# A change to a kernel

A Trainium2 kernel in Tile. Each change is traced through the code before it is run; then its result is given, and at the end why.

## The inputs

The reference program's inputs, by name, type and shape:

~~~text
L0_attn_x: float32 [4, 512, 256]
L0_attn_Wq_down: float32 [256, 48]
L0_attn_q_norm_w: float32 [48]
L0_attn_Wq_up: float32 [48, 2048]
L0_attn_Wq_rope: float32 [256, 1024]
L0_attn_Wkv_down: float32 [256, 64]
L0_attn_kv_norm_w: float32 [64]
L0_attn_Wk_up: float32 [64, 2048]
L0_attn_Wv_up: float32 [64, 2048]
L0_attn_Wk_rope: float32 [256, 1024]
L0_attn_Wout: float32 [2048, 256]
L0_ffn_gate_w: float32 [16, 256]
L0_ffn_W1: float32 [16, 176, 256]
L0_ffn_W2: float32 [16, 256, 176]
L0_ffn_W3: float32 [16, 176, 256]
L0_ffn_Ws1: float32 [352, 256]
L0_ffn_Ws2: float32 [256, 352]
L0_ffn_Ws3: float32 [352, 256]
L0_c: float32 [4, 256]
L0_wmod: float32 [256, 1536]
~~~

## The kernel

This version passes the check below. Parts that the changes do not touch are left out, as marked.

~~~python
from collections import deque
from contextlib import ExitStack
import numpy as np
import concourse.bass as bass
import concourse.tile as tile
from concourse import mybir
from concourse.bass import ts
from concourse.masks import make_identity
from concourse._compat import with_exitstack
F32 = mybir.dt.float32
I32 = mybir.dt.int32
AF = mybir.ActivationFunctionType
ALU = mybir.AluOpType
AX = mybir.AxisListType
PSUM = bass.MemoryType.PSUM
DRAM = bass.MemoryType.DRAM
P = 128
B, S, D = 4, 512, 256
NT = S // P
KD = D // P
H, HD, RD = 16, 128, 64
NPAIR = H // 2
DQ, DKV = 48, 64
E, I = 16, 176
NG, TOPG, TOPK = 4, 2, 4
SH = 2 * I
NB = B * NT
T = B * S
I2 = I - P
NFS = (SH + P - 1) // P
LASTS = SH - (NFS - 1) * P
CAP = T
XS = E * CAP + P
NTILE = (T * TOPK + E * (P - 1)) // P
EARLY = -((E * (P - 1) - (T - S) * TOPK) // P)
ROW = D + 2
NOWHERE = 1 << 20
LN_EPS = 1e-5
# ... lines 39 to 45 stand in the diff
SWAP = [i ^ 1 for i in range(32)]
@with_exitstack
def adaln_block(ctx: ExitStack, tc: tile.TileContext, a: dict):
    nc = tc.nc
    const = ctx.enter_context(tc.tile_pool(name="const", bufs=1))
    ident = const.tile([P, P], F32, name="ident")
    make_identity(nc, ident)
    x = const.tile([P, B * NT, D], F32, name="x")
    gw = const.tile([P, KD, E], F32, name="gw")
    before = const.tile([P, E, E], F32, name="before")
    tri = const.tile([P, P], F32, name="tri")
    ones = const.tile([P, P], F32, name="ones")
    kth = const.tile([P, TOPK, E], F32, name="kth")
    first = const.tile([P, E], F32, name="first")
    number = const.tile([P, 1], F32, name="number")
    dest = const.tile([P, NB, TOPK], I32, name="dest")
    modT = const.tile([P, 4, B], F32, name="modT")
    run = const.tile([P, E], F32, name="run")
    zero = const.tile([1, S], F32, name="zero")
    nc.vector.memset(zero, 0.0)
    half = const.tile([P, 2 * NT], F32, name="half")
    nc.vector.memset(half, -0.5)
    dram = ctx.enter_context(tc.tile_pool(name="dram", bufs=1, space=DRAM))
    xs = dram.tile([XS, ROW], F32, name="xs")
    ys = dram.tile([T * TOPK, D], F32, name="ys")
    modd = dram.tile([B, 4, D], F32, name="modd")
    h2d = dram.tile([B, P, KD, S], F32, name="h2d")
    tabs = [dram.tile([n, 2], I32, name=f"tab{i}") for i, n in enumerate((EARLY, NTILE - EARLY))]
    fill = const.tile([P, ROW], F32, name="fill")
    taken = const.tile([P, E], F32, name="taken")
    psum = ctx.enter_context(tc.tile_pool(name="psum", bufs=2, space=PSUM))
    one = ctx.enter_context(tc.tile_pool(name="one", bufs=1))
    mw0 = ctx.enter_context(tc.tile_pool(name="mw0", bufs=MW[0]))
    x_dram = a["x"].rearrange("b (t p) d -> p (b t) d", p=P)
# ... lines 80 to 109 stand in the diff
            si = s[:, t : t + 2].unsqueeze(3).to_broadcast(shape)
# ... lines 111 to 140 stand in the diff
                nc.tensor.matmul(
# ... lines 142 to 147 stand in the diff
            nc.vector.tensor_scalar(s, s, 1.0, None, ALU.add)
# ... lines 149 to 157 stand in the diff
            ms.rearrange("p t (g e) -> p t g e", g=NG),
# ... lines 159 to 165 stand in the diff
        nc.vector.tensor_copy(upto[:, 0, :], run)
        for t in range(NT):
            nc.vector.tensor_tensor(upto[:, t + 1, :], upto[:, t, :], sel[:, t, :], ALU.add)
        nc.vector.tensor_copy(run, upto[:, NT, :])
        yield
# ... lines 171 to 176 stand in the diff
        )
        nc.vector.tensor_tensor(sel, sel, s, ALU.mult)
        tot = one.tile([P, NT], F32, tag="tot", name=f"tot_{b}")
        nc.vector.tensor_reduce(tot, sel, AX.X, ALU.add)
        rt = one.tile([P, NT], F32, tag="rt", name=f"rt_{b}")
        nc.vector.reciprocal(rt, tot)
# ... lines 183 to 194 stand in the diff
            nc.vector.tensor_tensor(
# ... lines 196 to 226 stand in the diff
        ni = small("ni", E, I32)
        v.tensor_scalar(ni, pn, float(P - 1) if late else 0.0, None, ALU.add)
        v.tensor_scalar(ni, ni, 7, None, ALU.arith_shift_right)
        n = small("n", E)
        v.tensor_copy(n, ni)
        if late:
# ... lines 233 to 238 stand in the diff
        v.tensor_tensor(ends, starts, n, ALU.add)
        done = small("done", E + 1)
        v.memset(done[:, 0:1], 1.0)
# ... lines 242 to 247 stand in the diff
            v.tensor_tensor(starts, starts, taken, ALU.subtract)
        else:
            v.tensor_scalar(taken, starts, -1.0, float(EARLY), ALU.mult, ALU.add)
            v.tensor_scalar(taken, taken, 0.0, None, ALU.max)
            v.tensor_tensor(taken, taken, n, ALU.min)
# ... lines 253 to 258 stand in the diff
        v.tensor_scalar(er[:, 1:2], er[:, 1:2], float(E * CAP), None, ALU.min)
        v.tensor_scalar(er[:, 0:1], er[:, 0:1], float(E - 1), None, ALU.min)
        ei = small("ei", 2, I32)
# ... lines 262 to 269 stand in the diff
        rope = aw.tile([P, 2, S], F32, name="rope")
        wqk = aw.tile([DQ, NPAIR, P], F32, name="wqk")
# ... lines 272 to 297 stand in the diff
            for t, n in ((before, "before"), (tri, "tri"), (ones, "ones"), (kth, "kth"), (first, "first"), (number, "number"), (dest, "dest")):
                nc.sync.dma_start(t, a[n])
            nc.sync.dma_start(fill, a["fill"])
            n = XS // P
# ... lines 302 to 340 stand in the diff
                    nc.tensor.matmul(
                        pq[:, i, :], wq[:, g * NPAIR + i, :], wk[:, g * NPAIR + i, :],
                        start=True, stop=True,
                    )
                nc.vector.tensor_scalar(
# ... lines 346 to 378 stand in the diff
                    nc.tensor.matmul(
# ... lines 380 to 389 stand in the diff
            nc.vector.tensor_scalar(ss[:, 0, :], ss[:, 0, :], 1.0 / DKV, RMS_EPS, ALU.mult, ALU.add)
# ... lines 391 to 420 stand in the diff
                d["qb"][j] = big.tile([P, 2, S], F32, tag="qb", name=f"qb_{b}_{j}")
            w, dst = (wqr, d["qb"][j]) if which == "q" else (wkr, d["kb"][j % 2])
            pp = psum.tile([P, S], F32, tag="proj", name=f"pp{which}_{b}_{j}")
            for k in range(KD):
# ... lines 425 to 447 stand in the diff
                pc, d["qb"][j][:, s, ts(t, P)], d["kb"][j % 2][:, s, :], start=True, stop=True
            )
            nm = tmp.tile([P, 1], F32, tag="nm", name=f"nm_{n}", bufs=4)
            nc.vector.tensor_reduce(nm, pc, AX.X, ALU.max, negate=True)
# ... lines 452 to 461 stand in the diff
            for t in range(NT):
                nc.tensor.transpose(pt[:, ts(t, P)], d["es"][s, t][:, ts(k, P)], ident)
            et = tmp.tile([P, S], F32, tag="et", name=f"et_{b}_{j}_{s}_{k}", bufs=8)
            if vector:
                nc.vector.tensor_copy(et, pt)
            else:
                nc.scalar.copy(et, pt)
            d["et"][s, k] = et
        def values(b, j, ks):
            d = st[b]
            if ks[0] == 0:
                d["cx"] = psum.tile([P, S], F32, tag="proj", name=f"cx_{b}_{j}")
            cx = d["cx"]
            for k in ks:
                for s in range(2):
                    nc.tensor.matmul(
# ... lines 478 to 486 stand in the diff
                d["po"] = [
                    psum.tile([P, 2, D], F32, tag=f"po{t2}", bufs=1, name=f"po_{b}_{t2}")
                    for t2 in range(NT // 2)
                ]
                for po in d["po"]:
                    nc.tensor.matmul(
                        po.rearrange("p t d -> p (t d)"), zero[:, 0:P], zero, start=True, stop=False
                    )
            for t in range(NT):
                nc.tensor.matmul(
# ... lines 497 to 565 stand in the diff
        late = int(i >= EARLY)
        at = i - EARLY * late
        _, (e, r) = nc.values_load_multi_w_load_instructions(
            tabs[late][at : at + 1, :], engines=[mybir.EngineType.SP], min_val=0, max_val=E * CAP,
            skip_runtime_bounds_check_because="both are clamped where they are computed",
        )
        e = nc.s_assert_within(
            e, 0, E - 1, skip_runtime_bounds_check_because="clamped where it is computed"
        )
        pool = mw0 if i % sum(MW) < MW[0] else mw
        we = pool.tile([P, KD * 2 * I + D], F32, tag="we", name=f"we_{i}")
        nc.sync.dma_start(we, a["we"][bass.ds(e, 1)].rearrange("o p n -> p (o n)"))
        wl = pool.tile([I2, D], F32, tag="wl", name=f"wl_{i}")
        nc.sync.dma_start(wl, a["wl"][bass.ds(e, 1)].rearrange("o p n -> p (o n)"))
        xt = pool.tile([P, ROW], F32, tag="xt", name=f"xt_{i}")
        d = nc.sync.dma_start(xt, xs[bass.ds(r, P), :])
        if not late:
            tc.declare_no_dep(d.ins, group="late", reason="the last batch's rows come behind these")
        return xt, we, wl
    def turn(xt, i):
        px = psum.tile([P, KD, P], F32, tag="st", bufs=4, name=f"px_{i}")
        for k in range(KD):
            nc.tensor.transpose(px[:, k, :], xt[:, ts(k, P)], ident)
        xT = mt.tile([P, KD, P], F32, tag="xT", name=f"xT_{i}", bufs=3)
        nc.vector.tensor_copy(xT, px)
        return xT
    def hidden(i, xT, we):
        ph = psum.tile([P, 2 * I], F32, tag="proj", name=f"ph_{i}")
        for k in range(KD):
            nc.tensor.matmul(
                ph, xT[:, k, :], we[:, k * 2 * I : (k + 1) * 2 * I],
                start=(k == 0), stop=(k == KD - 1),
# ... lines 598 to 600 left out
        nc.vector.tensor_tensor(g, g, ph[:, I:], ALU.mult)
        return g
    def back(i, g):
        pg = psum.tile([P, 2, P], F32, tag="st", bufs=4, name=f"pgT_{i}")
        nc.tensor.transpose(pg[:, 0, :], g[:, 0:P], ident)
        nc.tensor.transpose(pg[0:I2, 1, :], g[:, P:], ident)
        gT = mt.tile([P, 2, P], F32, tag="gT", name=f"gT_{i}")
        nc.scalar.copy(gT[:, 0, :], pg[:, 0, :])
        nc.vector.tensor_copy(gT[0:I2, 1, :], pg[0:I2, 1, :])
        return gT
    def output(i, gT, xt, we, wl):
        py = psum.tile([P, D], F32, tag=f"po{i % 2}", bufs=1, name=f"py_{i}")
        nc.tensor.matmul(py, gT[:, 0, :], we[:, KD * 2 * I :], start=True, stop=False)
        nc.tensor.matmul(py, gT[0:I2, 1, :], wl, start=False, stop=True)
        y = mt.tile([P, D], F32, tag="y", name=f"y_{i}", bufs=12)
        nc.scalar.activation(y, py, AF.Copy, scale=xt[:, D : D + 1])
        s = nc.gpsimd.indirect_dma_start(
            out=ys[:, :],
            out_offset=bass.IndirectOffsetOnAxis(ap=xt[:, D + 1 : D + 2].bitcast(I32), axis=0),
            in_=y, in_offset=None, bounds_check=T * TOPK - 1, oob_is_err=False,
        )
        tc.declare_no_dep(s.ins, group="out", reason="each row is written once")
        tc.add_to_no_dep_group("out", s.ins)
    loaded, turned, g = {}, {}, {}
    last = route(B - 1)
    for i in range(-2, NTILE):
        if i + 2 < NTILE:
            loaded[i + 2] = load(i + 2)
            turned[i + 2] = turn(loaded[i + 2][0], i + 2)
        if i >= 0:
            gT = back(i, g.pop(i))
        if 0 <= i + 1 < NTILE:
# ... lines 633 to 644 stand in the diff
    ws2 = mt.tile([P, NFS, D], F32, name="ws2", bufs=1)
    nc.sync.dma_start(ws2[:, 0 : NFS - 1, :], a["ws2"][0 : (NFS - 1) * P, :].rearrange("(f p) d -> p f d", p=P))
    nc.sync.dma_start(ws2[0:LASTS, NFS - 1, :], a["ws2"][(NFS - 1) * P : SH, :])
    gb = mt.tile([P, B, D], F32, name="gb", bufs=1)
    nc.sync.dma_start(gb, modd[:, 3, :].unsqueeze(0).to_broadcast([P, B, D]))
    h2T = {}
    for b in range(B):
        h2T[b] = mt.tile([P, KD, S], F32, name=f"h2_{b}", bufs=1)
        nc.sync.dma_start(h2T[b], h2d[b])
    def combine(t):
        yt = mt.tile([P, TOPK, D], F32, tag="yt", name=f"yt_{t}", bufs=4)
        nc.sync.dma_start(
            yt, ys[t * P * TOPK : (t + 1) * P * TOPK, :].rearrange("(p k) d -> p k d", k=TOPK)
        )
        nc.vector.tensor_tensor(yt[:, 0:2, :], yt[:, 0:2, :], yt[:, 2:4, :], ALU.add)
        nc.gpsimd.tensor_tensor(yt[:, 0, :], yt[:, 0, :], yt[:, 1, :], ALU.add)
        nc.vector.tensor_tensor(yt[:, 0, :], yt[:, 0, :], gb[:, t // NT, :], ALU.mult)
        nc.gpsimd.tensor_tensor(x[:, t, :], x[:, t, :], yt[:, 0, :], ALU.add)
    def shared(b):
        gs = []
        for f in range(NFS):
            m = P if f < NFS - 1 else LASTS
            p = [psum.tile([P, S], F32, tag=("st", "proj")[i], bufs=(4, 2)[i], name=f"ps{i}_{b}_{f}") for i in range(2)]
            for i in range(2):
                for k in range(KD):
                    nc.tensor.matmul(
                        p[i][0:m, :], ws13[:, k, i * SH + f * P : i * SH + f * P + m], h2T[b][:, k, :],
                        start=(k == 0), stop=(k == KD - 1),
                    )
            g = mt.tile([P, S], F32, tag="sg", name=f"sg_{b}_{f}", bufs=6)
            nc.scalar.activation(g[0:m, :], p[0][0:m, :], AF.Silu)
            nc.vector.tensor_tensor(g[0:m, :], g[0:m, :], p[1][0:m, :], ALU.mult)
            gs.append(g)
        for t in range(NT):
            pz = psum.tile([P, D], F32, tag="st", bufs=4, name=f"pz_{b}_{t}")
            for f in range(NFS):
                m = P if f < NFS - 1 else LASTS
                nc.tensor.matmul(
                    pz, gs[f][0:m, ts(t, P)], ws2[0:m, f, :], start=(f == 0), stop=(f == NFS - 1)
                )
            z = mt.tile([P, D], F32, tag="z", name=f"z_{b}_{t}", bufs=4)
            nc.vector.tensor_tensor(z, pz, gb[:, b, :], ALU.mult)
# ... lines 687 to 701 left out
def kernel(**inputs):
# ... lines 703 to 709 left out
    fill = np.zeros((P, ROW), np.float32)
    fill[:, D + 1] = np.full(P, NOWHERE, np.int32).view(np.float32)
    token = np.arange(T, dtype=np.int32).reshape(NB, P).T
    arrays = {
# ... lines 714 to 718 left out
        "kvn": np.tile(v["L0_attn_kv_norm_w"], 2).reshape(P, 1),
# ... lines 720 to 753 left out
~~~

## The check

Each version is built for the chip and then run in the instruction-level simulator with its race detector on. The run must end, and the outputs must be finite and agree with the reference within bounds. A version can fail by a data race, a semaphore race, a deadlock, NaN or inf, wrong values, a read of memory that it has not written, or a refusal by the build. The simulator fills memory that was never written with NaN and refuses most reads of bytes that still belong to an earlier tile. Tile gives a tile its slot at its first write; tiles of one tag take their slots in the order in which the code first writes them, while other ready work may be reordered; a deadlock over slots is found when the kernel is built. The race detector takes semaphore waits and drains, with what follows from them, as order. Queue order serves between TensorE's matmuls and transposes, except in the row-tile case below; on another engine it does not order a compute instruction's write after an earlier compute instruction's read, whatever the distance. It also counts as data races, when nothing orders them, two engines on one PSUM bank and 32-partition quadrant, reads included; two matmuls from different row tiles of one tiling mode into one bank and quadrant; and two Pool instructions in which different Q7 cores both read or both write the same 16 partitions, the cores being counted from each operand's start partition. A wait on an engine's compute instruction covers its earlier compute instructions. Most reads of SBUF or PSUM bytes last written under another tensor's name are refused, padding included.

## Change 1, to the kernel above

~~~diff
--- before.py
+++ after.py
@@ -39,7 +39,9 @@
 RMS_EPS = 1e-6
 FLIPS = {1: ((0, 0), (0, 1), (0, 2)), 2: ((0, 3), (1, 0), (1, 1)), 5: ((1, 2), (1, 3))}
 VALUES = {6: (0, 1), 7: (2, 3)}
-ROUTE_AT = (0, 4, 5, 6, 12)
+SCALED_BY_ACT = (3, 4, 6, 7)
+DOWN_IN, ROUTE_IN = (0, 3), (1, 2, 6, 7)
+ROUTE_STEPS = 2
 MW = (3, 7)
 THETA = 10000.0
 SCALE = (HD + RD) ** -0.5
@@ -80,30 +82,35 @@
     out_dram = a["out"].rearrange("b (t p) d -> p (b t) d", p=P)
     def rsqrt(out, var, n):
         nc.gpsimd.tensor_tensor(out, var, half[:, 0:n], ALU.pow)
-    def norm(pool, b, name, tag):
+    def norm(pool, b, name, tag, out):
         st = pool.tile([P, NT, 6], F32, tag="st", name=f"st_{name}")
         mv = pool.tile([P, NT, 2], F32, tag="mv", name=f"mv_{name}")
         for t in range(NT):
             nc.vector.bn_stats(st[:, t, :], x[:, b * NT + t, :])
             nc.vector.bn_aggr(mv[:, t, :], st[:, t, :])
+            yield
         ve = pool.tile([P, NT], F32, tag="ve", name=f"ve_{name}")
         nc.vector.tensor_scalar(ve, mv[:, :, 1], LN_EPS, None, ALU.add)
         rs = pool.tile([P, NT], F32, tag="rs", name=f"rs_{name}")
         rsqrt(rs, ve, NT)
         xn = pool.tile([P, NT, D], F32, tag=tag, name=f"xn_{name}")
+        out.append(xn)
+        yield
         for t in range(NT):
             nc.vector.tensor_scalar(
                 xn[:, t, :], x[:, b * NT + t, :], mv[:, t, 0:1], rs[:, t : t + 1],
                 ALU.subtract, ALU.mult,
             )
-        return xn
+            if t % 2:
+                yield
     routed = {}
     rows = {}
     def spread(b):
         rows[b] = one.tile([P, 3, D], F32, tag="rows", name=f"rows_{b}", bufs=2)
         nc.sync.dma_start(rows[b], modd[b : b + 1, 0:3, :].to_broadcast([P, 3, D]))
-    def rank(name, s, n):
+    def rank(name, s, n, out):
         r = one.tile([P, NT, n], F32, tag="rk", name=f"rk_{name}")
+        out.append(r)
         for t in range(0, NT, 2):
             shape = [P, 2, n, n]
             sj = s[:, t : t + 2].unsqueeze(2).to_broadcast(shape)
@@ -111,30 +118,39 @@
             gr = one.tile(shape, F32, tag="gr", name=f"gr_{name}_{t}")
             eq = one.tile(shape, F32, tag="eq", name=f"eq_{name}_{t}")
             nc.vector.tensor_tensor(gr, sj, si, ALU.is_gt)
+            if n > NG:
+                yield
             nc.vector.tensor_tensor(eq, sj, si, ALU.is_equal)
+            if n > NG:
+                yield
             nc.vector.tensor_tensor(
                 eq, eq, before[:, 0:n, 0:n].unsqueeze(1).to_broadcast(shape), ALU.mult
             )
+            if n > NG:
+                yield
             nc.vector.tensor_tensor(gr, gr, eq, ALU.add)
+            if n > NG:
+                yield
             nc.vector.tensor_reduce(r[:, t : t + 2], gr, AX.X, ALU.add)
-        return r
+            yield
     def route(b):
-        xn = norm(one, b, f"f{b}", "xnf")
+        xn = []
+        yield from norm(one, b, f"f{b}", "xnf", xn)
+        xn = xn[0]
         h2T = one.tile([P, KD, S], F32, tag="h2T", name=f"h2T_{b}")
-        nc.gpsimd.tensor_tensor(
-            xn, xn, rows[b][:, 2, :].unsqueeze(1).to_broadcast([P, NT, D]), ALU.mult
-        )
         for t in range(NT):
+            nc.gpsimd.tensor_tensor(xn[:, t, :], xn[:, t, :], rows[b][:, 2, :], ALU.mult)
             nc.gpsimd.tensor_tensor(xn[:, t, :], xn[:, t, :], rows[b][:, 1, :], ALU.add)
-        yield
+        for _ in range(3):
+            yield
         for k in range(KD):
             pt = psum.tile([P, S], F32, tag="st", bufs=4, name=f"pf_{b}_{k}")
             for t in range(NT):
                 nc.tensor.transpose(pt[:, ts(t, P)], xn[:, t, ts(k, P)], ident)
+            yield
             nc.vector.tensor_copy(h2T[:, k, :], pt)
-            if k == KD - 1:
-                nc.sync.dma_start(h2d[b], h2T)
-            yield
+        nc.sync.dma_start(h2d[b], h2T)
+        yield
         pg = psum.tile([P, NT, E], F32, tag="st", bufs=4, name=f"pgate_{b}")
         for t in range(NT):
             for k in range(KD):
@@ -142,6 +158,7 @@
                     pg[:, t, :], h2T[:, k, ts(t, P)], gw[:, k, :],
                     start=(k == 0), stop=(k == KD - 1),
                 )
+        yield
         s = one.tile([P, NT, E], F32, tag="s", name=f"s_{b}")
         if b < B - 1:
             nc.scalar.activation(s, pg, AF.Exp, scale=-1.0)
@@ -149,9 +166,12 @@
             nc.vector.reciprocal(s, s)
         else:
             nc.scalar.activation(s, pg, AF.Sigmoid)
+        yield
         gs = one.tile([P, NT, NG], F32, tag="gs", name=f"gs_{b}")
         nc.vector.tensor_reduce(gs, s.rearrange("p t (g e) -> p t g e", g=NG), AX.X, ALU.max)
-        gm = rank(f"g{b}", gs, NG)
+        gm = []
+        yield from rank(f"g{b}", gs, NG, gm)
+        gm = gm[0]
         nc.vector.tensor_scalar(gm, gm, float(TOPG), None, ALU.is_lt)
         ms = one.tile([P, NT, E], F32, tag="ms", name=f"ms_{b}")
         nc.vector.tensor_tensor(
@@ -159,7 +179,9 @@
             s.rearrange("p t (g e) -> p t g e", g=NG),
             gm.unsqueeze(3).to_broadcast([P, NT, NG, E // NG]), ALU.mult,
         )
-        r = rank(f"e{b}", ms, E)
+        r = []
+        yield from rank(f"e{b}", ms, E, r)
+        r = r[0]
         sel = one.tile([P, NT, E], F32, tag="sel", name=f"sel_{b}")
         nc.vector.tensor_scalar(sel, r, float(TOPK), None, ALU.is_lt)
         upto = one.tile([P, NT + 1, E], F32, tag="upto", name=f"upto_{b}")
@@ -171,6 +193,7 @@
         pp = psum.tile([P, NT, E], F32, tag="st", bufs=4, name=f"ppos_{b}")
         nc.tensor.matmul(pp, tri, sel, start=True, stop=False)
         nc.tensor.matmul(pp, ones, upto[:, 0:NT, :], start=False, stop=True)
+        yield
         sv = one.tile([P, NT, 2, E], F32, tag="sv", name=f"sv_{b}")
         nc.vector.tensor_tensor(
             sv[:, :, 0, :], pp, first.unsqueeze(1).to_broadcast([P, NT, E]), ALU.add
@@ -183,12 +206,14 @@
         nc.vector.tensor_tensor(
             sv[:, :, 1, :], sel, rt.unsqueeze(2).to_broadcast([P, NT, E]), ALU.mult
         )
+        yield
         shape = [P, NT, TOPK, E]
         eq = one.tile(shape, F32, tag="eq", name=f"eqk_{b}")
         nc.vector.tensor_tensor(
             eq, r.unsqueeze(2).to_broadcast(shape), kth.unsqueeze(1).to_broadcast(shape),
             ALU.is_equal,
         )
+        yield
         sw = one.tile([P, 2, NT, TOPK], F32, tag="sw", name=f"sw_{b}")
         for i in range(2):
             m = one.tile(shape, F32, tag="gr", name=f"mk_{b}_{i}")
@@ -196,31 +221,35 @@
                 m, eq, sv[:, :, i, :].unsqueeze(2).to_broadcast(shape), ALU.mult
             )
             nc.vector.tensor_reduce(sw[:, i], m, AX.X, ALU.add)
+            yield
         si = one.tile([P, NT, TOPK], I32, tag="si", name=f"si_{b}", bufs=2)
         nc.vector.tensor_copy(si, sw[:, 0])
-        routed[b] = xn, sw, si
-    def dispatch(b, t):
-        xn, sw, si = routed[b]
-        h = one.tile([P, TOPK, ROW], F32, tag="hr", name=f"hr_{b}_{t}", bufs=2)
-        nc.vector.tensor_copy(
-            h[:, :, 0:D], xn[:, t, :].unsqueeze(1).to_broadcast([P, TOPK, D])
-        )
-        nc.vector.tensor_copy(h[:, :, D], sw[:, 1, t, :])
-        nc.vector.tensor_copy(h[:, :, D + 1].bitcast(I32), dest[:, b * NT + t, :])
-        for k in range(TOPK):
-            i = nc.gpsimd.indirect_dma_start(
-                out=xs[:, :],
-                out_offset=bass.IndirectOffsetOnAxis(ap=si[:, t, k : k + 1], axis=0),
-                in_=h[:, k, :], in_offset=None, bounds_check=XS - 1, oob_is_err=False,
+        for t in range(NT):
+            h = one.tile([P, TOPK, ROW], F32, tag="hr", name=f"hr_{b}_{t}", bufs=2)
+            nc.vector.tensor_copy(
+                h[:, :, 0:D], xn[:, t, :].unsqueeze(1).to_broadcast([P, TOPK, D])
             )
-            tc.declare_no_dep(i.ins, group="scatter", reason="each row is written once")
-            tc.add_to_no_dep_group("scatter", i.ins)
-            if b == B - 1:
-                tc.add_to_no_dep_group("late", i.ins)
+            nc.vector.tensor_copy(h[:, :, D], sw[:, 1, t, :])
+            nc.vector.tensor_copy(h[:, :, D + 1].bitcast(I32), dest[:, b * NT + t, :])
+            for k in range(TOPK):
+                i = nc.gpsimd.indirect_dma_start(
+                    out=xs[:, :],
+                    out_offset=bass.IndirectOffsetOnAxis(ap=si[:, t, k : k + 1], axis=0),
+                    in_=h[:, k, :], in_offset=None, bounds_check=XS - 1, oob_is_err=False,
+                )
+                tc.declare_no_dep(i.ins, group="scatter", reason="each row is written once")
+                tc.add_to_no_dep_group("scatter", i.ins)
+                if b == B - 1:
+                    tc.add_to_no_dep_group("late", i.ins)
+            for _ in range(3):
+                yield
+        if b >= B - 2:
+            yield from schedule(b - B + 2)
     def schedule(late):
         n_tiles = NTILE - EARLY if late else EARLY
         pn = psum.tile([P, E], F32, tag="st", bufs=4, name=f"pn_{late}")
         nc.tensor.matmul(pn, ones, run, start=True, stop=True)
+        yield
         def small(name, w, dt=F32):
             return one.tile([P, w], dt, tag=f"sch_{name}", name=f"{name}_{late}")
         v = nc.vector
@@ -233,6 +262,7 @@
             v.tensor_tensor(n, n, taken, ALU.subtract)
         m = one.tile([P, E, E], F32, tag="gr", name=f"m_{late}")
         v.tensor_tensor(m, before, n.unsqueeze(1).to_broadcast([P, E, E]), ALU.mult)
+        yield
         starts = small("starts", E)
         v.tensor_reduce(starts, m, AX.X, ALU.add)
         ends = small("ends", E)
@@ -242,6 +272,7 @@
         v.tensor_scalar(done[:, 1:], ends, number, None, ALU.is_le)
         er = small("er", 2)
         v.tensor_reduce(er[:, 0:1], done[:, 1:], AX.X, ALU.add)
+        yield
         its = small("its", E)
         v.tensor_tensor(its, done[:, 0:E], done[:, 1:], ALU.subtract)
         if late:
@@ -253,6 +284,7 @@
         v.tensor_tensor(its, its, starts, ALU.mult)
         past = small("past", 1)
         v.tensor_reduce(past, its, AX.X, ALU.add)
+        yield
         v.tensor_tensor(past, number, past, ALU.subtract)
         v.tensor_scalar(past, past, float(P), None, ALU.mult)
         v.scalar_tensor_tensor(er[:, 1:2], er[:, 0:1], float(CAP), past, ALU.mult, ALU.add)
@@ -262,8 +294,13 @@
         v.tensor_copy(ei, er)
         nc.sync.dma_start(tabs[late], ei[0:n_tiles, :])
     order = ExitStack()
+    order.enter_context(
+        tc.manual_schedule(engines={getattr(mybir.EngineType, e) for e in ("PE", "DVE", "Activation", "SP")})
+    )
     with ExitStack() as actx:
         aw = actx.enter_context(tc.tile_pool(name="aw", bufs=1))
+        big = actx.enter_context(tc.tile_pool(name="big", bufs=2))
+        tmp = actx.enter_context(tc.tile_pool(name="tmp", bufs=2))
         wdown = aw.tile([P, KD, DKV + DQ], F32, name="wdown")
         wqr = aw.tile([P, KD, H * RD], F32, name="wqr")
         wkr = aw.tile([P, KD, H * RD], F32, name="wkr")
@@ -272,26 +309,36 @@
         wvo = aw.tile([P, NPAIR, D], F32, name="wvo")
         qn = aw.tile([DQ, 1], F32, name="qn")
         kvn = aw.tile([P, 1], F32, name="kvn")
-        with tc.tile_pool(name="setup", bufs=1) as sp:
-            cT = sp.tile([P, KD, B], F32, name="cT")
-            wmod = sp.tile([P, KD, 6 * D], F32, name="wmod")
-            wq = sp.tile([P, H, DQ], F32, name="wq")
-            wk = sp.tile([P, H, DKV], F32, name="wk")
-            wv = sp.tile([P, H, DKV], F32, name="wv")
-            wo = sp.tile([P, H, D], F32, name="wo")
-            nc.sync.dma_start(cT, a["cT"].rearrange("(k p) b -> p k b", p=P))
-            nc.sync.dma_start(x[:, 0:NT, :], x_dram[:, 0:NT, :])
-            nc.scalar.dma_start(wmod, a["wmod"].rearrange("(k p) n -> p k n", p=P))
-            nc.sync.dma_start(wdown, a["wdown"].rearrange("(k p) n -> p k n", p=P))
-            nc.sync.dma_start(qn, a["qn"])
-            nc.sync.dma_start(kvn, a["kvn"])
-            nc.scalar.dma_start(wq, a["wqT"].rearrange("(h p) r -> p h r", p=P))
-            nc.scalar.dma_start(wk, a["wkT"].rearrange("(h p) r -> p h r", p=P))
-            nc.sync.dma_start(wqr, a["wqr"].rearrange("(k p) n -> p k n", p=P))
-            nc.sync.dma_start(wkr, a["wkr"].rearrange("(k p) n -> p k n", p=P))
-            nc.sync.dma_start(rope, a["rope"])
-            nc.scalar.dma_start(wv, a["wvT"].rearrange("(h p) r -> p h r", p=P))
-            nc.scalar.dma_start(wo, a["wo"].rearrange("(h p) d -> p h d", p=P))
+        cT = aw.tile([P, KD, B], F32, name="cT")
+        sc = aw.tile([P, KD, B], F32, name="sc")
+        wm = a["wmod"].rearrange("(k p) n -> p k n", p=P)
+        wmod = [one.tile([P, KD, 2 * D], F32, tag="xnf", name="wmod0")]
+        wq = one.tile([P, H, DQ], F32, tag="h2T", name="wq")
+        wk = big.tile([P, H, DKV], F32, tag="qb", name="wk")
+        wv = [tmp.tile([P, H // 2, DKV], F32, tag="e", name=f"wv{i}", bufs=12) for i in range(2)]
+        wo = [tmp.tile([P, 2, D], F32, tag="et", name=f"wo{i}", bufs=8) for i in range(NPAIR)]
+        nc.sync.dma_start(cT, a["cT"].rearrange("(k p) b -> p k b", p=P))
+        nc.sync.dma_start(x[:, 0:NT, :], x_dram[:, 0:NT, :])
+        nc.sync.dma_start(wmod[0], wm[:, :, 0 : 2 * D])
+        nc.sync.dma_start(wdown, a["wdown"].rearrange("(k p) n -> p k n", p=P))
+        nc.sync.dma_start(kvn, a["kvn"])
+        nc.sync.dma_start(qn, a["qn"])
+        nc.sync.dma_start(wqr, a["wqr"].rearrange("(k p) n -> p k n", p=P))
+        nc.sync.dma_start(wq, a["wqT"].rearrange("(h p) r -> p h r", p=P))
+        nc.sync.dma_start(wk, a["wkT"].rearrange("(h p) r -> p h r", p=P))
+        nc.sync.dma_start(rope, a["rope"])
+        nc.sync.dma_start(wkr, a["wkr"].rearrange("(k p) n -> p k n", p=P))
+        wvT = a["wvT"].rearrange("(h p) r -> p h r", p=P)
+        woT = a["wo"].rearrange("(h p) d -> p h d", p=P)
+        for i in range(2):
+            nc.sync.dma_start(wv[i], wvT[:, ts(i, H // 2), :])
+        for i in range(NPAIR):
+            nc.sync.dma_start(wo[i], woT[:, ts(i, 2), :])
+        nc.vector.memset(run, 0.0)
+        def rest():
+            for i in range(2):
+                wmod.append(big.tile([P, KD, 2 * D], F32, tag=f"kb{i}", name=f"wmod{i + 1}"))
+                nc.sync.dma_start(wmod[-1], wm[:, :, (2 + 2 * i) * D : (4 + 2 * i) * D])
             for b in range(1, B):
                 nc.sync.dma_start(x[:, ts(b, NT), :], x_dram[:, ts(b, NT), :])
             nc.sync.dma_start(gw, a["gw"].rearrange("(k p) n -> p k n", p=P))
@@ -302,39 +349,19 @@
             xsv = xs.rearrange("(p n) c -> p n c", p=P)
             for i in range(0, n, 32):
                 m = min(32, n - i)
-                nc.sync.dma_start(xsv[:, i : i + m, :], fill.unsqueeze(1).to_broadcast([P, m, ROW]))
-            nc.vector.memset(run, 0.0)
-            sc = sp.tile([P, KD, B], F32, name="sc")
+                nc.gpsimd.dma_start(xsv[:, i : i + m, :], fill.unsqueeze(1).to_broadcast([P, m, ROW]))
+        def modulate():
             nc.scalar.activation(sc, cT, AF.Silu)
             pm = psum.tile([P, 4, B], F32, tag="st", bufs=4, name="pm")
             for m in range(4):
                 for k in range(KD):
                     nc.tensor.matmul(
-                        pm[:, m, :], wmod[:, k, ts(m, P)], sc[:, k, :],
+                        pm[:, m, :], wmod[0][:, k, ts(m, P)], sc[:, k, :],
                         start=(k == 0), stop=(k == KD - 1),
                     )
             nc.vector.tensor_copy(modT, pm)
             nc.vector.tensor_scalar(modT[:, 2:4, :], modT[:, 2:4, :], 1.0, None, ALU.add)
-            def gate_floor(g, sign):
-                nc.vector.tensor_scalar(sign, g, 0.0, 2.0, ALU.is_ge, ALU.mult)
-                nc.vector.tensor_scalar(sign, sign, -1.0, None, ALU.add)
-                nc.vector.tensor_tensor(g, g, sign, ALU.mult)
-                nc.vector.scalar_tensor_tensor(g, g, 0.25, sign, ALU.max, ALU.mult)
-            mod = sp.tile([B, 4, D], F32, name="mod")
-            for i in range(2):
-                pg = psum.tile([B, 2, D], F32, tag="proj", name=f"pg_{i}")
-                for k in range(KD):
-                    nc.tensor.matmul(
-                        pg.rearrange("b i d -> b (i d)"), sc[:, k, :],
-                        wmod[:, k, (2 + 2 * i) * D : (4 + 2 * i) * D],
-                        start=(k == 0), stop=(k == KD - 1),
-                    )
-                nc.vector.tensor_copy(mod[:, 2 * i : 2 * i + 2, :], pg)
-            nc.vector.tensor_scalar(mod[:, 2], mod[:, 2], 1.0, None, ALU.add)
-            for i in (0, 3):
-                sgn = sp.tile([B, D], F32, tag="sgn", name=f"sgn_{i}")
-                gate_floor(mod[:, i], sgn)
-            nc.sync.dma_start(modd, mod)
+        def absorb():
             for g in range(2):
                 pq = psum.tile([DQ, NPAIR, DKV], F32, tag="st", bufs=4, name=f"pwqk_{g}")
                 for i in range(NPAIR):
@@ -346,33 +373,56 @@
                     wqk[:, ts(g, NPAIR // 2), :].rearrange("p j (i r) -> p (j i) r", i=2),
                     pq, qn, SCALE, ALU.mult, ALU.mult,
                 )
-            nc.gpsimd.tensor_scalar(wqr, wqr, SCALE, None, ALU.mult)
+        def gates():
             for g in range(NPAIR // 2):
-                pv = psum.tile([P, 2, D], F32, tag="proj", name=f"pwvo_{g}")
+                pv = psum.tile([P, 2, D], F32, tag="st", bufs=4, name=f"pwvo_{g}")
                 for i in range(2):
                     for s in range(2):
                         h = 4 * g + 2 * i + s
                         nc.tensor.matmul(
-                            pv[s * 64 : (s + 1) * 64, i, :], wv[:, h, :], wo[:, h, :],
-                            start=True, stop=True,
+                            pv[s * 64 : (s + 1) * 64, i, :], wv[h // NPAIR][:, h % NPAIR, :],
+                            wo[h // 2][:, h % 2, :], start=True, stop=True,
                         )
+                yield
                 nc.vector.tensor_scalar(wvo[:, ts(g, 2), :], pv, kvn, None, ALU.mult)
-        big = actx.enter_context(tc.tile_pool(name="big", bufs=2))
-        tmp = actx.enter_context(tc.tile_pool(name="tmp", bufs=2))
+            mod = one.tile([B, 4, D], F32, tag="h2T", name="mod")
+            for i in range(2):
+                pg = psum.tile([B, 2, D], F32, tag="st", bufs=4, name=f"pg_{i}")
+                for k in range(KD):
+                    nc.tensor.matmul(
+                        pg.rearrange("b i d -> b (i d)"), sc[:, k, :], wmod[1 + i][:, k, :],
+                        start=(k == 0), stop=(k == KD - 1),
+                    )
+                yield
+                nc.vector.tensor_copy(mod[:, 2 * i : 2 * i + 2, :], pg)
+            nc.vector.tensor_scalar(mod[:, 2], mod[:, 2], 1.0, None, ALU.add)
+            for i in (0, 3):
+                yield
+                g = mod[:, i]
+                sign = tmp.tile([B, D], F32, tag="sign", name=f"sign_{i}", bufs=1)
+                nc.vector.tensor_scalar(sign, g, 0.0, 2.0, ALU.is_ge, ALU.mult)
+                nc.vector.tensor_scalar(sign, sign, -1.0, None, ALU.add)
+                nc.vector.tensor_tensor(g, g, sign, ALU.mult)
+                nc.vector.scalar_tensor_tensor(g, g, 0.25, sign, ALU.max, ALU.mult)
+            nc.sync.dma_start(modd, mod)
         st = {}
         def down(b):
             hT = big.tile([P, KD, S], F32, tag="hT", name=f"hT_{b}")
-            xn = norm(one, b, f"a{b}", "xna")
-            yield
+            kb = [big.tile([P, 2, S], F32, tag=f"kb{i}", name=f"kb{i}_{b}") for i in range(2)]
+            d = st[b] = dict(hT=hT, kb=kb, qb={}, e={}, et={}, ctxT={})
+            xn = []
+            yield from norm(one, b, f"a{b}", "xna", xn)
+            xn = xn[0]
             for k in range(KD):
                 pt = psum.tile([P, S], F32, tag="st", bufs=4, name=f"pt_{b}_{k}")
                 for t in range(NT):
                     nc.tensor.transpose(pt[:, ts(t, P)], xn[:, t, ts(k, P)], ident)
+                yield
                 nc.vector.tensor_scalar(
                     hT[:, k, :], pt, modT[:, 2 + k, b : b + 1], modT[:, k, b : b + 1],
                     ALU.mult, ALU.add,
                 )
-                yield
+            yield
             pd = psum.tile([P, NT, DKV + DQ], F32, tag="st", bufs=4, name=f"pd_{b}")
             for t in range(NT):
                 for k in range(KD):
@@ -380,10 +430,12 @@
                         pd[:, t, :], hT[:, k, ts(t, P)], wdown[:, k, :],
                         start=(k == 0), stop=(k == KD - 1),
                     )
+            yield
             cr = one.tile([P, NT, DKV + DQ], F32, tag="cr", name=f"cr_{b}")
             nc.scalar.copy(cr, pd)
             sq = one.tile([P, NT, DKV + DQ], F32, tag="sq", name=f"sq_{b}")
             nc.vector.tensor_tensor(sq, cr, cr, ALU.mult)
+            yield
             ss = one.tile([P, 2, NT], F32, tag="ss", name=f"ss_{b}")
             nc.vector.tensor_reduce(ss[:, 0, :], sq[:, :, 0:DKV], AX.X, ALU.add)
             nc.vector.tensor_reduce(ss[:, 1, :], sq[:, :, DKV:], AX.X, ALU.add)
@@ -391,30 +443,32 @@
             nc.vector.tensor_scalar(ss[:, 1, :], ss[:, 1, :], 1.0 / DQ, RMS_EPS, ALU.mult, ALU.add)
             rr = one.tile([P, 2, NT], F32, tag="rr", name=f"rr_{b}")
             rsqrt(rr.rearrange("p c t -> p (c t)"), ss.rearrange("p c t -> p (c t)"), 2 * NT)
-            ckv = big.tile([P, NT, 2, DKV], F32, tag="ckv", name=f"ckv_{b}")
+            yield
+            ckv = d["ckv"] = big.tile([P, NT, 2, DKV], F32, tag="ckv", name=f"ckv_{b}")
             rk = rr[:, 0, :].unsqueeze(2).to_broadcast([P, NT, DKV])
             for i in range(2):
                 nc.vector.tensor_tensor(ckv[:, :, i, :], cr[:, :, 0:DKV], rk, ALU.mult)
+            yield
+            pk = psum.tile([P, S], F32, tag="st", bufs=4, name=f"pk_{b}")
+            for t in range(NT):
+                nc.tensor.transpose(pk[:, ts(t, P)], ckv[:, t].rearrange("p i r -> p (i r)"), ident)
             cq = one.tile([P, NT, DQ], F32, tag="cq", name=f"cq_{b}")
             nc.vector.tensor_tensor(
                 cq, cr[:, :, DKV:], rr[:, 1, :].unsqueeze(2).to_broadcast([P, NT, DQ]), ALU.mult
             )
             yield
-            pk = psum.tile([P, S], F32, tag="st", bufs=4, name=f"pk_{b}")
-            for t in range(NT):
-                nc.tensor.transpose(pk[:, ts(t, P)], ckv[:, t].rearrange("p i r -> p (i r)"), ident)
-            kb = [big.tile([P, 2, S], F32, tag=f"kb{i}", name=f"kb{i}_{b}") for i in range(2)]
-            for i in range(2):
-                for s in range(2):
-                    r = slice(s * 64, s * 64 + 64)
-                    nc.vector.tensor_scalar(kb[i][r, s, :], pk[r, :], kvn[r, :], None, ALU.mult)
-            yield
             pc = psum.tile([DQ, S], F32, tag="st", bufs=4, name=f"pc_{b}")
             for t in range(NT):
                 nc.tensor.transpose(pc[:, ts(t, P)], cq[:, t, :], ident)
-            cqT = big.tile([DQ, S], F32, tag="cqT", name=f"cqT_{b}")
+            for s in range(2):
+                r = slice(s * 64, s * 64 + 64)
+                nc.vector.tensor_scalar(kb[0][r, s, :], pk[r, :], kvn[r, :], None, ALU.mult)
+            yield
+            for s in range(2):
+                r = slice(s * 64, s * 64 + 64)
+                nc.scalar.activation(kb[1][r, s, :], pk[r, :], AF.Copy, scale=kvn[r, :])
+            cqT = d["cqT"] = big.tile([DQ, S], F32, tag="cqT", name=f"cqT_{b}")
             nc.scalar.copy(cqT, pc)
-            st[b] = dict(hT=hT, ckv=ckv, kb=kb, cqT=cqT, qb={}, e={}, et={}, ctxT={})
         def turned(b, j, which):
             d = st[b]
             if which == "q":
@@ -425,23 +479,28 @@
                 nc.tensor.matmul(
                     pp, w[:, k, ts(j, P)], d["hT"][:, k, :], start=(k == 0), stop=(k == KD - 1)
                 )
-            t1 = tmp.tile([P, S], F32, tag="t1", name=f"t1{which}_{b}_{j}")
-            t2 = tmp.tile([P, S], F32, tag="t2", name=f"t2{which}_{b}_{j}", bufs=1)
-            nc.vector.tensor_tensor(t1, pp, rope[:, 0, :], ALU.mult)
-            nc.vector.tensor_tensor(t2, pp, rope[:, 1, :], ALU.mult)
-            t3 = tmp.tile([P, S], F32, tag="t3", name=f"t3{which}_{b}_{j}", bufs=1)
-            nc.vector.stream_shuffle(t3, t2, SWAP)
-            nc.gpsimd.tensor_tensor(dst[0:64, 1, :], t1[0:64, :], t3[0:64, :], ALU.add)
-            nc.gpsimd.tensor_tensor(dst[64:128, 0, :], t1[64:128, :], t3[64:128, :], ALU.add)
+            def after():
+                t1 = tmp.tile([P, S], F32, tag="t1", name=f"t1{which}_{b}_{j}")
+                t2 = tmp.tile([P, S], F32, tag="t2", name=f"t2{which}_{b}_{j}", bufs=1)
+                nc.vector.tensor_tensor(t2, pp, rope[:, 1, :], ALU.mult)
+                t3 = tmp.tile([P, S], F32, tag="t3", name=f"t3{which}_{b}_{j}", bufs=1)
+                nc.vector.tensor_tensor(t1, pp, rope[:, 0, :], ALU.mult)
+                nc.vector.stream_shuffle(t3, t2, SWAP)
+                nc.gpsimd.tensor_tensor(dst[0:64, 1, :], t1[0:64, :], t3[0:64, :], ALU.add)
+                nc.gpsimd.tensor_tensor(dst[64:128, 0, :], t1[64:128, :], t3[64:128, :], ALU.add)
+            return after
         def absorbed(b, j):
             d = st[b]
             qb = d["qb"][j]
             pa = psum.tile([P, S], F32, tag="proj", name=f"pa_{b}_{j}")
             nc.tensor.matmul(pa, wqk[:, j, :], d["cqT"], start=True, stop=True)
-            nc.scalar.copy(qb[0:64, 0, :], pa[0:64, :])
-            nc.scalar.copy(qb[64:128, 1, :], pa[64:128, :])
-        def scores(b, j, s, t):
+            def after():
+                nc.scalar.copy(qb[0:64, 0, :], pa[0:64, :])
+                nc.scalar.copy(qb[64:128, 1, :], pa[64:128, :])
+            return after
+        def scores(b, j, slot):
             d = st[b]
+            s, t = divmod(slot, NT)
             n = f"{b}_{j}_{s}_{t}"
             pc = psum.tile([P, S], F32, tag="st", bufs=4, name=f"psc_{n}")
             nc.tensor.matmul(
@@ -452,10 +511,15 @@
             e = tmp.tile([P, S], F32, tag="e", name=f"e_{n}", bufs=12)
             den = tmp.tile([P, 1], F32, tag="den", name=f"den_{n}", bufs=4)
             nc.scalar.activation(e, pc, AF.Exp, bias=nm, accum_out=den)
-            rd = tmp.tile([P, 1], F32, tag="rd", name=f"rd_{n}", bufs=4)
-            nc.vector.reciprocal(rd, den)
-            nc.vector.tensor_scalar(e, e, rd, None, ALU.mult)
             d["e"][s, t] = e
+            def after():
+                rd = tmp.tile([P, 1], F32, tag="rd", name=f"rd_{n}", bufs=4)
+                nc.vector.reciprocal(rd, den)
+                if slot in SCALED_BY_ACT:
+                    nc.scalar.activation(e, e, AF.Copy, scale=rd)
+                else:
+                    nc.vector.tensor_scalar(e, e, rd, None, ALU.mult)
+            return after
         def flip(b, j, s, k, vector=False):
             d = st[b]
             pt = psum.tile([P, S], F32, tag="st", bufs=4, name=f"ptr_{b}_{j}_{s}_{k}")
@@ -478,9 +542,11 @@
                         cx[s * 64 : s * 64 + 64, :], d["ckv"][:, k, 0, :], d["et"][s, k],
                         start=(k == 0), stop=(k == NT - 1),
                     )
-            if ks[-1] == NT - 1:
-                d["ctxT"][j] = big.tile([P, S], F32, tag="ctxT", name=f"ctxT_{b}_{j}")
-                nc.vector.tensor_copy(d["ctxT"][j], cx)
+            def after():
+                if ks[-1] == NT - 1:
+                    d["ctxT"][j] = big.tile([P, S], F32, tag="ctxT", name=f"ctxT_{b}_{j}")
+                    nc.scalar.copy(d["ctxT"][j], cx)
+            return after
         def project(b, j):
             d = st[b]
             if j == 0:
@@ -497,69 +563,92 @@
                     d["po"][t // 2][:, t % 2, :], d["ctxT"][j][:, ts(t, P)], wvo[:, j, :],
                     start=False, stop=(j == NPAIR - 1 and t % 2 == 1),
                 )
-            if j == NPAIR - 1:
-                for t2 in range(NT // 2):
-                    o = one.tile([P, 2, D], F32, tag="o", name=f"o_{b}_{t2}", bufs=2)
-                    nc.vector.tensor_tensor(
-                        o, d["po"][t2], rows[b][:, 0, :].unsqueeze(1).to_broadcast([P, 2, D]), ALU.mult
-                    )
-                    xs = x[:, b * NT + 2 * t2 : b * NT + 2 * t2 + 2, :]
-                    nc.gpsimd.tensor_tensor(xs, xs, o, ALU.add)
-        def extra(b, j, slot):
-            if (j, slot) == (6, 0):
-                spread(b)
-            if b > 0:
-                if (j, slot) == (1, 1):
-                    steps["route"] = route(b - 1)
-                if (j, slot) in ((1, 1), (2, 1), (2, 2), (3, 1), (4, 1)):
-                    next(steps["route"], None)
-                if (j, slot) == (5, 1) and b == B - 1:
-                    schedule(0)
-                for t, at in enumerate(((5, 0), (5, 7), (6, 1), (6, 7))):
-                    if at == (j, slot):
-                        dispatch(b - 1, t)
-            if b + 1 < B:
-                if (j, slot) == (1, 2):
-                    steps["down"] = down(b + 1)
-                if slot == 2 and 1 <= j <= 6:
-                    next(steps["down"], None)
-        steps = {}
-        for _ in down(0):
+            def after():
+                if j == NPAIR - 1:
+                    for t2 in range(NT // 2):
+                        o = one.tile([P, 2, D], F32, tag="o", name=f"o_{b}_{t2}", bufs=2)
+                        nc.vector.tensor_tensor(
+                            o, d["po"][t2], rows[b][:, 0, :].unsqueeze(1).to_broadcast([P, 2, D]), ALU.mult
+                        )
+                        xs = x[:, b * NT + 2 * t2 : b * NT + 2 * t2 + 2, :]
+                        nc.gpsimd.tensor_tensor(xs, xs, o, ALU.add)
+            return after
+        steps = {"down": deque(), "route": deque()}
+        def step(kind):
+            q = steps[kind]
+            while q:
+                try:
+                    next(q[0])
+                    return
+                except StopIteration:
+                    q.popleft()
+        def step_all(kind):
+            while steps[kind]:
+                step(kind)
+        first_down = down(0)
+        for _ in range(7):
+            next(first_down)
+        modulate()
+        nc.gpsimd.tensor_scalar(wqr, wqr, SCALE, None, ALU.mult)
+        for _ in range(4):
+            next(first_down)
+        turned(0, 0, "q")()
+        absorb()
+        turned_k = turned(0, 0, "k")
+        for _ in first_down:
             pass
-        turned(0, 0, "q")
-        turned(0, 0, "k")
-        absorbed(0, 0)
+        turned_k()
+        absorbed(0, 0)()
+        rest()
+        steps["route"].append(gates())
         pairs = [(b, j) for b in range(B) for j in range(NPAIR)]
+        then_do = []
         for g, (b, j) in enumerate(pairs):
             prev = pairs[g - 1] if g else None
             then = pairs[g + 1] if g + 1 < len(pairs) else None
             for slot in range(2 * NT):
-                scores(b, j, slot // NT, slot % NT)
+                if (j, slot) == (0, 0) and b + 1 < B:
+                    steps["down"].append(down(b + 1))
+                if (j, slot) == (1, 1) and b:
+                    steps["route"].append(route(b - 1))
+                if (j, slot) == (6, 0):
+                    spread(b)
+                todo, then_do = then_do, [scores(b, j, slot)]
+                for f in todo:
+                    f()
                 if slot == 0 and g > 1:
-                    project(*pairs[g - 2])
+                    then_do.append(project(*pairs[g - 2]))
                 if prev is not None:
                     for s, k in FLIPS.get(slot, ()):
                         flip(*prev, s, k)
                     if slot in VALUES:
-                        values(*prev, VALUES[slot])
+                        then_do.append(values(*prev, VALUES[slot]))
                 if then is not None:
                     if slot == 3:
-                        turned(*then, "q")
+                        then_do.append(turned(*then, "q"))
                     if slot == 4:
-                        turned(*then, "k")
+                        then_do.append(turned(*then, "k"))
                     if slot == 5:
-                        absorbed(*then)
-                extra(b, j, slot)
+                        then_do.append(absorbed(*then))
+                if slot in DOWN_IN or j == 0:
+                    step("down" if steps["down"] else "route")
+                elif slot in ROUTE_IN:
+                    step("route")
+            if j == NPAIR - 2:
+                step_all("down")
             st[b]["es"] = st[b].pop("e")
             st[b]["e"] = {}
         prev = pairs[-1]
-        project(*pairs[-2])
+        for f in then_do:
+            f()
+        step_all("route")
+        project(*pairs[-2])()
         for k in range(NT):
             for s in range(2):
                 flip(*prev, s, k, s == 1)
             if k % 2:
-                values(*prev, (k - 1, k))
-        project(*prev)
+                values(*prev, (k - 1, k))()
+        project(*prev)()
     mw = ctx.enter_context(tc.tile_pool(name="mw", bufs=MW[1]))
     mt = ctx.enter_context(tc.tile_pool(name="mt", bufs=2))
     def load(i):
@@ -633,12 +722,9 @@
             g[i + 1] = hidden(i + 1, turned.pop(i + 1), loaded[i + 1][1])
         if i >= 0:
             output(i, gT, *loaded.pop(i))
-        if i in ROUTE_AT:
-            next(last, None)
-        if i - ROUTE_AT[-1] in (1, 3, 5, 7):
-            dispatch(B - 1, (i - ROUTE_AT[-1]) // 2)
-        if i == ROUTE_AT[-1] + 1:
-            schedule(1)
+        if i >= 0:
+            for _ in range(ROUTE_STEPS):
+                next(last, None)
     order.close()
     ws13 = mt.tile([P, KD, 2 * SH], F32, name="ws13", bufs=1)
     nc.sync.dma_start(ws13, a["ws13"].rearrange("(k p) n -> p k n", p=P))
~~~

### Trace

1. The hunks, in the diff's order.
 - Constants: `ROUTE_AT` goes; `SCALED_BY_ACT`, `DOWN_IN`, `ROUTE_IN`, `ROUTE_STEPS` come.
 - `norm`, `rank`: become generators that hand the result back through a list; tags st, mv, xnf/xna, rk, gr, eq.
 - `route`: more yields, per-t Pool multiply, dispatch folded in (hr, xs), `schedule` run from it for the last two batches; PSUM tag "st" (4 banks).
 - `schedule`: yields only.
 - `order`: `manual_schedule` over PE, DVE, Activation, SP.
 - Set-up: the pool `setup` goes. `wmod` moves to tags xnf, kb0, kb1; `wq` and `mod` to h2T; `wk` to qb; `wv` (2 tiles) to "e" (12); `wo` (8 tiles) to "et" (8). The fill of xs moves to the Pool queue.
 - `modulate`, `absorb`, `gates`: split from set-up; the pwvo and pg banks move from "proj" to "st".
 - `down`: more yields; kb[1] is written by ACT.
 - `turned`, `absorbed`, `scores`, `values`, `project`: the tail is returned as `after`, run one slot later.
 - Main loop: deques "down" and "route", `step`, `step_all`.
 - Tail: `next(last, None)` twice per i.

2. Sizes of the borrowed slots. wmod part: 2*512*4 = 4096 B, and xnf, kb0 and kb1 hold 4096. wq: 16*48*4 = 3072 in h2T's 4096. wk: 4096 in qb's 4096. wv: 8*64*4 = 2048 in e's 2048. wo: 2*256*4 = 2048 in et's 2048. mod: 4096. No tag grows.

3. PSUM total: st 4 + proj 2 + po0 + po1 = 8 banks, what the Trainium skill gives per partition. The largest st tile, pd, is 4*112*4 = 1792 B, and `pv` is 2048 B, so each fits one bank.

4. Steps of `down`. `norm` yields at t = 0..3 (4), after `out.append(xn)` (5), at t = 1 and 3 (6, 7). Step 8 transposes k=0; step 9 reads it and transposes k=1; step 10 reads `pt_b_1`; 11 does pd; 12 cr/sq; 13 rr; 14 ckv; 15 pk; 16 pc and kb[0]; 17 kb[1] and cqT. For batch 0, seven nexts stop before any read of `modT`, then `modulate()` writes it, and four more reach pd. `turned(0, 0, "q")` finds both halves of hT written. Closed by `for _ in range(7)`.

5. Do kb0 and kb1 come free for batch 1? kb0 has 2 slots: kb0_0 and wmod1. kb0_1 is first written in step 16 of down(1). Eight steps run at j=0, then two per pair (slots 0 and 3), so step 16 is j=4 slot 3. `gates` steps at slots 1, 2, 6, 7 of j=1 onward: steps 5 and 6, which issue the matmuls reading wmod[1] and wmod[2], fall in j=2. The order is good.

6. Is wvo written before `project(0, 0)` at g=2 slot 0? Gates step 2 (j=1 slot 2) writes wvo[:, 0:2]; steps 3 and 4 write up to 5; step 5 (j=2 slot 1) writes 6 and 7, needed by project(0,6) much later. In order, if the gates steps can run at all.

7. When does gates first run, against the tiles it must release? At j=0, `step("down" if steps["down"] else "route")` takes down on all eight slots, since down(1) was appended at slot 0 and has 17 steps. At j=1 slot 0, `DOWN_IN` takes down step 9. The first route step is j=1 slot 1, at the end of the slot.

8. What sits ahead of it in that slot? The order is `scores`, the earlier `after`s, then `for s, k in FLIPS.get(slot, ())`: slot 1 gives (0,0), (0,1), (0,2), with prev = (0,0). These are the first flips of the kernel. Each takes an st bank, transposes on PE, then allocates `et` with bufs=8 and runs `nc.scalar.copy(et, pt)`.

9. Is an et slot free? `wo = [tmp.tile([P, 2, D], F32, tag="et", name=f"wo{i}", bufs=8) for i in range(NPAIR)]` makes 8 tiles, all written by SP's DMAs during set-up. Their only reader is the matmul in `gates`, `wo[h // 2][:, h % 2, :]`. None is released before gates step 1. So all 8 slots are taken and the first flip's copy on ACT waits for pwvo_0, which frees wo0 and wo1.

10. Can PE get to pwvo_0? With written order on PE, it comes after the three flips' transposes and needs its own st bank. The st banks at that point:
 - `pt_1_1`, transposed in down step 9 at slot 0; its reader is step 10, at slot 3.
 - the psc of slots 0 and 1: their exps precede the flip copies on ACT, so both come free.
 - pt of flip (0,0), (0,1), (0,2): three banks, read only by the blocked ACT copies.

 That is 1 + 3 = 4 of 4. `pv` needs a fifth bank.

11. Can something else free a bank? The flip banks need ACT, whose next instruction is the copy waiting for an et slot. `pt_1_1` needs DVE's `tensor_scalar` into hT at slot 3. DVE first meets slot 2's `tensor_reduce(nm, pc, ...)`, whose matmul stands behind pwvo_0 on PE. SP reads neither the banks nor wo. The e slots at this time are 10 e tiles + 2 wv = 12, enough for slots 0 and 1, so ACT really does reach the copy. The cycle: PE waits for an st bank held by a flip; ACT's flip copy waits for an et slot held by wo; wo waits for PE's pwvo_0; DVE waits for PE.

12. Might reordering break the cycle? Before the change `order = ExitStack()` was empty and other ready work could move, so pwvo could have gone ahead. Now `tc.manual_schedule(engines={... "PE", "DVE", "Activation", "SP"})` covers every engine in the cycle. By its name it keeps the written order; how the builder treats it is not printed, and that is the one uncertain point. Order among tiles of one tag does not help either: `pv` is later in st than the flips.

13. The "proj" banks: pp of q (slot 3, read at 4), pp of k (4, read at 5), pa (5, read at 6), cx (6 to the next slot 0). Never more than 2 at once. po is read at g=8b+9 slot 1, before the next `project(b+1, 0)` at g=8b+10. Both close.

14. rows has 2 slots: rows_3 at b=3 (6,0) needs rows_1 free. Route(0) gets 28 steps in b=1 and finishes in b=2, where route(1) then starts and reads rows_1 around its step 8, long before. Closed.

15. The tail. EARLY = 33 and NTILE = 79. The first late load is called at i=31. Two steps per i from 0 to 30 give 62; route(3) has 49 yields (7+3+2+1+1+1+2+10+1+1+1+1+2+12+4), so 50 steps. tabs[1] is written before the load that reads it.

16. Weighing. Layout, sizes, the borrowed kb slots and the tail all close. The fault is in the order at j=1 slot 1: three flips need et slots that wo holds, ahead of the gates step that would free them, with `pt_1_1` in the fourth bank. It does not depend on timing if the four engines keep written order. The forecast is a deadlock over slots, found when the kernel is built, before any data could be judged.

Verdict before the run: it deadlocks (chance of passing: 14 in 100).

### Result

The version deadlocked.

~~~text
DeadlockException: Deadlock detected!
Tile et_0_0_0_0_475 (needed by I-476, InstTensorCopy from kernel.py::532) is waiting for a slot of tag 'et' of pool 'tmp' (bufs=8); all of that tag's slots are held by wo0_123, wo1_124, wo2_125, wo3_126, wo4_127, wo5_128, wo6_129, wo7_130.
Tile pwvo_0_491 (needed by I-492, InstMatmult from kernel.py::382) is waiting for a slot of tag 'st' of pool 'psum' (bufs=4); all of that tag's slots are held by pt_1_1_455, ptr_0_0_0_0_470, ptr_0_0_0_1_477, ptr_0_0_0_2_484.
If the tiles on a line above must be live at the same time, raise bufs= for their tag or give some of them another tag.
  line 836, in kernel: with tile.TileContext(nc) as tc:
~~~

## Trying a fix

Steps 9 to 11 found this: `et_0_0_0_0_475` waits for `wo0_123` to `wo7_130`, and `pwvo_0_491` for `pt_1_1_455` and three `ptr` tiles. `wv0` likewise holds one of the `e` slots. All four `pwvo` matmul groups must precede pair 1; pair 0 has no flips.

~~~diff
--- before.py
+++ after.py
@@ -631,4 +631,6 @@
                     if slot == 5:
                         then_do.append(absorbed(*then))
+                if g == 0 and slot >= NT:
+                    step("route")
                 if slot in DOWN_IN or j == 0:
                     step("down" if steps["down"] else "route")
~~~

Slots 4 to 7 of pair 0 issue all four `pwvo` groups, so PE releases every `wo` and `wv` before the first flip. Entering slot 1 of pair 1, `pwvo_3` and `pt_1_1` hold two `st` banks, and two remain for scores and flips. `pg_0` then replaces `pwvo_3`. No space is added. The main risk is a later deadlock or race that the first one hid, in `route` or the tail; the bank counts there close. Chance of passing: 77 in 100.

The patched version passed the check.

The run confirms that moving gates steps 1 to 4 into pair 0 cures the deadlock over slots; the patched version was not run on a chip. "All four `pwvo` matmul groups must precede pair 1" is too strong: slot 1's flips take `et` slots that the first two groups free, slot 2's flips the last one of the second and those of the third, and slot 5's flips those of the fourth. A group may even stand just behind flips whose copies wait for it, if PE can still get an `st` bank for it. Given up is freedom on PE: later pair 0 scores now stand behind matmuls that wait for the `wo` loads.

## Why change 1 failed

The message shows the rule at work: a tile waits until its tag has a free slot. A slot comes free only when the last use of its holder has been scheduled. Before the change `wv` and `wo` lay in the pool `setup`, and their matmuls were written ahead of the main loop, so no flip could meet them. The read of `pt_1_1` that would free the fourth bank is written behind slot 2's `tensor_reduce` on DVE, and that one needs a matmul written behind `pwvo_0` on PE. With these engines kept in written order there is no way round.

In the patched version the readers of `wo` again precede the first flip.

On a chip. The build stops while the instructions are being ordered, so no program exists and nothing reaches a chip.

The trace in hindsight. Steps 7 to 11 decided it, and they hold.

Step 3 is false in "The largest st tile, pd": pd is 1792 B, while `pv` and the [P, S] tiles are 2048 B.

Step 14 is false in "Route(0) gets 28 steps in b=1". down(2) ends at j=5 slot 0, so the five later slots in `DOWN_IN` fall to route, which makes 33. route(0) needs 46 steps, so it still ends in b=2.

Step 12 is false in "so pwvo could have gone ahead": `pwvo_0` shares the tag `st` with the flips and is written after them, so it cannot take its bank before they do. What free order could have moved is DVE's read of `pt_1_1`, which frees a bank. The step's guess that `manual_schedule` keeps the written order agrees with the reported cycle. Step 11 counted the `e` slots for slots 0 and 1 but did not go on to slot 2, where the two `wv` tiles leave none free until flip (0,3)'s transposes have read pair 0's.

To carry over. When set-up tiles borrow a rotating tag's slots and their readers sit in a stepped generator, check that the step with their last reader can still run while the next use of that tag waits. On engines kept in written order, when the tag has no free slot for that use, it must either stand ahead of that use, or stand behind nothing that waits for the use and, if it writes a new PSUM tile, get a bank for it.
